# A change to a kernel

A Trainium2 kernel in Tile for eight cores. Each change is traced through the code before it is run; then its result is given, and at the end why.

## The inputs

From the reference program:

~~~python
kernel_name = 'mk_seq_preln_d1_jaxref_r8_8ba3ef'
~~~

The reference program's inputs, by name, type and shape, before any split over the cores:

~~~text
L0_attn_x: bfloat16 [4, 1024, 128]
L0_attn_Wq: bfloat16 [128, 128]
L0_attn_bq: bfloat16 [128]
L0_attn_Wk: bfloat16 [128, 128]
L0_attn_bk: bfloat16 [128]
L0_attn_Wv: bfloat16 [128, 128]
L0_attn_bv: bfloat16 [128]
L0_attn_Wo: bfloat16 [128, 128]
L0_attn_bo: bfloat16 [128]
L0_ffn_Wg: bfloat16 [128, 8]
L0_ffn_Ws1: bfloat16 [128, 256]
L0_ffn_Ws3: bfloat16 [128, 256]
L0_ffn_Ws2: bfloat16 [256, 128]
L0_ffn_We1: bfloat16 [8, 128, 256]
L0_ffn_We3: bfloat16 [8, 128, 256]
L0_ffn_We2: bfloat16 [8, 256, 128]
~~~

## The kernel

This version passes the check below.

~~~python
from contextlib import ExitStack
import ml_dtypes
import numpy as np
from concourse import bass, mybir
BF = mybir.dt.bfloat16
FH = mybir.dt.float16
F32 = mybir.dt.float32
ACT = mybir.ActivationFunctionType
ALU = mybir.AluOpType
ENG = mybir.EngineType
EPS = 1e-5
H, NS = 16, 4
SCALE = 1.0 / float(np.sqrt(8.0))
def input_shard_spec():
    return {"L0_attn_x": (("core_a", "core_b"), None, None)}
def kernel(tc, ins, outs):
    nc = tc.nc
    out = outs[0]
    x = ins["L0_attn_x"]
    par = nc.gpsimd.partition_id() & 1
    par_pe = {}
    k = np.arange(128)[:, None]
    i = np.arange(64)[None, :]
    masks = np.stack([np.where(k <= 2 * i + p, 1.0, 0.0) for p in range(2)], 0).astype(ml_dtypes.bfloat16)
    mask_d = nc.inline_tensor(masks, name="causal_masks")
    hm = np.zeros((128, H, 128), np.float16)
    for h in range(H):
        hm[8 * h : 8 * h + 8, h, :] = 1.0
    hm_d = nc.inline_tensor(hm, name="head_masks")
    eyes = np.stack([np.eye(128, dtype=ml_dtypes.bfloat16).view(np.float16), np.eye(128, dtype=np.float16)], 1)
    id_d = nc.inline_tensor(eyes, name="idents_bf_fh")
    with ExitStack() as st:
        cp = st.enter_context(tc.sbuf_pool(name="const", bufs=1))
        wk = st.enter_context(tc.sbuf_pool(name="work", bufs=2))
        pp = st.enter_context(tc.sbuf_pool(name="probs", bufs=10))
        sm = st.enter_context(tc.sbuf_pool(name="small", bufs=4))
        psS = st.enter_context(tc.psum_pool(name="psS", bufs=3))
        psA = st.enter_context(tc.psum_pool(name="psA", bufs=1))
        tl = st.enter_context(tc.sbuf_pool(name="tail", bufs=8))
        x4 = st.enter_context(tc.sbuf_pool(name="x2", bufs=NS))
        x_sb = cp.tile([128, 8, 128], BF, name="x_sb")
        xv = x[0].rearrange("(s p) d -> p s d", p=128)
        idents = cp.tile([128, 2, 128], FH, name="idents")
        ident, idh = idents[:, 0, :].bitcast(BF), idents[:, 1, :]
        wraw = cp.tile([128, 4, 128], BF, name="wraw")
        bqk = cp.tile([128, 2], BF, name="bqk")
        hmask = cp.tile([128, H, 128], FH, name="hmask")
        bvo = cp.tile([128, 2, 128], BF, name="bvo")
        cmask = cp.tile([128, 64], BF, name="cmask")
        xq = cp.tile([128, NS, 128], BF, name="xq")
        wg = cp.tile([128, 8], BF, name="wg")
        w1 = cp.tile([128, 9, 256], BF, name="w1")
        w3 = cp.tile([128, 9, 256], BF, name="w3")
        w2 = cp.tile([128, 9, 2, 128], BF, name="w2")
        def attn_in(nm):
            return ins["L0_attn_" + nm]
        def ffn_in(nm):
            return ins["L0_ffn_" + nm]
        nc.sync.dma_start(out=x_sb[:, 0:2, :], in_=xv[:, 0:2, :])
        nc.scalar.dma_start(out=idents[:], in_=id_d[:, :, :])
        nc.sync.dma_start(out=wraw[:, 0, :], in_=attn_in("Wq")[:, :])
        nc.scalar.dma_start(out=wraw[:, 1, :], in_=attn_in("Wk")[:, :])
        nc.sync.dma_start(out=x_sb[:, 2:4, :], in_=xv[:, 2:4, :])
        nc.sync.dma_start(out=bqk[:, 0:1], in_=attn_in("bq")[:, None])
        nc.sync.dma_start(out=hmask[:, 0:8, :], in_=hm_d[:, 0:8, :])
        nc.sync.dma_start(out=bqk[:, 1:2], in_=attn_in("bk")[:, None])
        nc.sync.dma_start(out=hmask[:, 8:16, :], in_=hm_d[:, 8:16, :])
        nc.sync.dma_start(out=wraw[:, 2, :], in_=attn_in("Wv")[:, :])
        nc.sync.dma_start(out=bvo[:, 0, :], in_=attn_in("bv")[None, :].to_broadcast([128, 128]))
        nc.sync.dma_start(out=x_sb[:, 4:8, :], in_=xv[:, 4:8, :])
        nc.sync.dma_start(out=wraw[:, 3, :], in_=attn_in("Wo")[:, :])
        nc.sync.dma_start(out=bvo[:, 1, :], in_=attn_in("bo")[None, :].to_broadcast([128, 128]))
        nc.sync.dma_start(out=wg[:], in_=ffn_in("Wg")[:, :])
        nc.sync.dma_start(out=w1[:, 8, :], in_=ffn_in("Ws1")[:, :])
        nc.sync.dma_start(out=w3[:, 8, :], in_=ffn_in("Ws3")[:, :])
        nc.sync.dma_start(out=w2[:, 8], in_=ffn_in("Ws2").rearrange("(c f) d -> f c d", f=128))
        nc.sync.dma_start(out=w1[:, 0:8, :], in_=ffn_in("We1").rearrange("e d f -> d e f"))
        nc.sync.dma_start(out=w3[:, 0:8, :], in_=ffn_in("We3").rearrange("e d f -> d e f"))
        for c in range(2):
            nc.sync.dma_start(out=w2[:, 0:8, c, :], in_=ffn_in("We2").rearrange("e (c f) d -> c f e d", f=128)[c])
        nhalf = cp.tile([128, 8], F32, name="nhalf")
        inv_e = cp.tile([128, 8], F32, name="inv_e")
        aall = cp.tile([128, NS, H, 8], FH, name="aall")
        vaug = cp.tile([128, 8, H, 9], BF, name="vaug")
        bqkf = cp.tile([128, 2], F32, name="bqkf")
        wT = cp.tile([128, 3, 128], BF, name="wT")
        woT = cp.tile([128, 128], FH, name="woT")
        epst = cp.tile([128, 1], F32, name="epst")
        xn = cp.tile([128, 8, 128], FH, name="xn")
        xT = cp.tile([128, 8, 128], FH, name="xT")
        kT = cp.tile([128, 8, 128], FH, name="kT")
        qm = [cp.tile([128, H, 128], FH, name=f"qm{j}") for j in range(NS)]
        mv = cp.tile([128, 8, 2], F32, name="mv")
        rstd = cp.tile([128, 8], F32, name="rstd")
        xb = cp.tile([128, NS, 128], F32, name="xb")
        osb = [cp.tile([128, 128], BF, name=f"osb{j}") for j in range(NS)]
        every = [cp.tile([128, 8, 128], BF, name=f"every{j}") for j in range(NS)]
        xTq = xT[:].rearrange("p s t -> p (s t)").rearrange("p (j i t) -> p j i t", j=NS, t=2)
        sched = ExitStack()
        sched.enter_context(tc.manual_schedule(engines={ENG.PE, ENG.Activation, ENG.DVE, ENG.Pool}))
        qs = {}
        def bn(src, mvt):
            stt = sm.tile([128, 6], F32, name="bnst")
            nc.vector.bn_stats(stt[:], src)
            nc.vector.bn_aggr(mvt, stt[:])
        sts = {}
        def p_stats1(j):
            sts[j] = sm.tile([128, 2, 6], F32, name="bnst2")
            for n in range(2):
                nc.vector.bn_stats(sts[j][:, n, :], x_sb[:, 2 * j + n, :])
        def p_stats2(j):
            for n in range(2):
                nc.vector.bn_aggr(mv[:, 2 * j + n, :], sts[j][:, n, :])
        def p_stats(j):
            p_stats1(j)
            p_stats2(j)
        def p_rstd_pool(j):
            sl = slice(2 * j, 2 * j + 2)
            ve = sm.tile([128, 2], F32, name="ve")
            nc.vector.tensor_scalar_add(ve[:], mv[:, sl, 1], EPS)
            nc.gpsimd.tensor_tensor(rstd[:, sl], ve[:], nhalf[:, 0:2], ALU.pow)
        def p_xn(j, eng):
            for s in (2 * j, 2 * j + 1):
                eng.tensor_scalar(xn[:, s, :], x_sb[:, s, :], mv[:, s, 0:1], rstd[:, s : s + 1], ALU.subtract, ALU.mult)
        def p_slot():
            return psA.tile([128, 512], F32, tag="misc", name="pro")
        def p_xT_mm(j, slot=None):
            pt = (p_slot() if slot is None else slot)[:, 0:128].bitcast(FH).rearrange("p (s t) -> p s t", s=2)
            for s in (2 * j, 2 * j + 1):
                nc.tensor.transpose(pt[:, s - 2 * j, :], xn[:, s, :], idh)
            return pt
        def p_xT_cp(j, pt):
            nc.vector.tensor_copy(xT[:, 2 * j : 2 * j + 2, :], pt)
        def p_qk_mm(j, slot=None):
            pk = (p_slot() if slot is None else slot)
            nc.tensor.matmul(pk[:, 0:128], wT[:, 0, :], xTq[:, j, :, bass.ds(par_pe[0], 1)], start=True, stop=True)
            nc.tensor.matmul(pk[:, 256:512], wT[:, 1, :], xT[:, 2 * j : 2 * j + 2, :], start=True, stop=True)
            return pk
        def p_qk_cp(j, pk):
            q = wk.tile([128, 128], FH, name="q")
            qs[j] = q
            nc.vector.tensor_scalar_add(q[:], pk[:, 0:128], bqkf[:, 0:1])
        def p_kT(j, pk, eng):
            kp = pk[:, 256:512].rearrange("p (s t) -> p s t", s=2)
            kt = kT[:, 2 * j : 2 * j + 2, :]
            if eng is nc.scalar:
                nc.scalar.activation(kt, kp, ACT.Identity, bias=bqkf[:, 1:2])
            else:
                eng.tensor_scalar_add(kt, kp, bqkf[:, 1:2])
        def p_qm(j, eng, h0, n):
            eng.tensor_tensor(qm[j][:, h0 : h0 + n, :], qs[j][:].unsqueeze(1).to_broadcast([128, n, 128]), hmask[:, h0 : h0 + n, :], ALU.mult)
        def p_v_mm(j, slot=None):
            pv_ = (p_slot() if slot is None else slot)[:, 256:512].rearrange("p (s t) -> p s t", s=2)
            for s in (2 * j, 2 * j + 1):
                nc.tensor.matmul(pv_[:, s - 2 * j, :], xT[:, s, :], wT[:, 2, :], start=True, stop=True)
            return pv_
        def p_v_cp(j, pv_):
            for s in (2 * j, 2 * j + 1):
                nc.vector.tensor_tensor(
                    vaug[:, s, :, 0:8],
                    pv_[:, s - 2 * j, :].rearrange("p (h d) -> p h d", h=H),
                    bvo[:, 0, :].rearrange("p (h d) -> p h d", h=H),
                    ALU.add,
                )
        def p_wT_mm(n, slot=None):
            pw = (p_slot() if slot is None else slot)[:, 128:192].bitcast(BF)
            nc.tensor.transpose(pw, wraw[:, n, :], ident)
            return pw
        def p_wT_cp(n, pw):
            nc.vector.tensor_copy(woT[:] if n == 3 else wT[:, n, :], pw)
        units = []
        for j in range(NS):
            order = [2 * j, 2 * j + 1] + list(range(2 * j))
            for kb in order:
                if kb == 2 * j + 1:
                    units.append((j, kb, list(range(16)), 64))
                else:
                    units.append((j, kb, list(range(8)), 0))
                    units.append((j, kb, list(range(8, 16)), 0))
        n_u = len(units)
        s_tiles, p_tiles, pv_t = {}, {}, {}
        last_of = {j: max(u for u in range(n_u) if units[u][0] == j) for j in range(NS)}
        pv_left = {j: sum(len(un[2]) for un in units if un[0] == j) for j in range(NS)}
        pv_first = {j: True for j in range(NS)}
        def e_qk(u):
            j, kb, heads, c0 = units[u]
            n = len(heads)
            s = psS.tile([128, 1024], F32, tag="S", name="S")
            s_tiles[u] = s
            for g in range(2):
                hs = heads[g * n // 2 : (g + 1) * n // 2]
                nc.tensor.matmul(
                    s[:, 512 * g : 512 * (g + 1)], kT[:, kb, :], qm[j][:, hs[0] : hs[-1] + 1, c0:128], start=True, stop=True
                )
        def e_exp(u):
            j, kb, heads, c0 = units[u]
            n, w = len(heads), 128 - c0
            p = pp.tile([128, n, w], BF, tag="P", name="P")
            p_tiles[u] = p
            nc.scalar.activation(p[:], s_tiles.pop(u)[:].rearrange("p (h q) -> p h q", h=n), ACT.Exp, scale=SCALE)
            if kb >= 2 * j:
                for g in range(0, n, 8):
                    ph = p[:, g : g + 8, 0:64]
                    nc.gpsimd.tensor_tensor(ph, ph, cmask[:].unsqueeze(1).to_broadcast([128, 8, 64]), ALU.mult)
        def e_pv(u):
            j, kb, heads, c0 = units[u]
            if j not in pv_t:
                pv_t[j] = psA.tile([128, H, 9], F32, tag="pv", name="pv")
            p = p_tiles.pop(u)
            for a, h in enumerate(heads):
                pv_left[j] -= 1
                nc.tensor.matmul(
                    pv_t[j][c0:128, h, :], p[:, a, :], vaug[:, kb, h, :], start=pv_first[j], stop=pv_left[j] == 0, skip_group_check=True
                )
                pv_first[j] = False
        x1s, x2Ts, ys = {}, {}, {}
        def normalise(j):
            pv = pv_t[j]
            rl = sm.tile([128, H], F32, name="rl")
            return [
                lambda: nc.vector.reciprocal(rl[:], pv[:, :, 8]),
                lambda: nc.vector.tensor_tensor(aall[:, j], pv[:, :, 0:8], rl[:].unsqueeze(2).to_broadcast([128, H, 8]), ALU.mult),
            ]
        gates = {}
        def e_gate(key):
            gates[key][0] -= 1
            if gates[key][0]:
                return
            _, pg, ex = gates.pop(key)
            nc.scalar.activation(ex[:], pg[:, :, 0:2], ACT.Exp, scale=-1.0)
        def g_slot_post(js, tag, last):
            n, j0 = len(js), js[0]
            def bank(shape, dt, name):
                return psA.tile(shape, dt, tag=tag, name=name)
            def small(shape, name):
                return sm.tile(shape, F32, name=name + str(n))
            yield []
            pt = bank([128, n, 128], FH, "pat")
            for i in range(n):
                nc.tensor.transpose(pt[:, i, :], aall[:, j0 + i].rearrange("p h d -> p (h d)"), idh)
            yield None
            aT = wk.tile([128, n, 128], FH, name=f"aT{n}")
            yield [lambda: nc.vector.tensor_copy(aT[:], pt[:])]
            po = bank([128, n, 128], F32, "po")
            for i in range(n):
                nc.tensor.matmul(po[:, i, :], aT[:, i, :], woT[:], start=True, stop=True)
            yield None
            x1 = tl.tile([128, n, 128], F32, name=f"x1_{n}")
            mv2 = small([128, n, 2], "mv2")
            stt = small([128, n, 6], "bnst")
            ve = small([128, n], "ve2")
            for i in range(n):
                x1s[j0 + i] = x1[:, i, :]
            yield (
                [lambda: nc.vector.tensor_tensor(x1[:], po[:], xb[:, j0 : j0 + n, :], ALU.add)]
                + [lambda i=i: nc.vector.bn_stats(stt[:, i, :], x1[:, i, :]) for i in range(n)]
                + [lambda i=i: nc.vector.bn_aggr(mv2[:, i, :], stt[:, i, :]) for i in range(n)]
                + [lambda: nc.vector.tensor_scalar_add(ve[:], mv2[:, :, 1], EPS)]
            )
            r2 = small([128, n], "r2")
            nc.gpsimd.tensor_tensor(r2[:], ve[:], nhalf[:, 0:n], ALU.pow)
            yield None
            if not last:
                yield []
                yield None
            xn2 = wk.tile([128, n, 128], FH, name=f"xn2_{n}")
            yield [
                lambda i=i: nc.vector.tensor_scalar(
                    xn2[:, i, :], x1[:, i, :], mv2[:, i, 0:1], r2[:, i : i + 1], ALU.subtract, ALU.mult
                )
                for i in range(n)
            ]
            pt2 = bank([128, n, 128], FH, "pt2")
            for i in range(n):
                nc.tensor.transpose(pt2[:, i, :], xn2[:, i, :], idh)
            yield None
            x2T = x4.tile([128, n, 9, 128], FH, name=f"x2T{n}")
            for i in range(n):
                x2Ts[j0 + i] = x2T[:, i]
            yield [lambda: nc.vector.tensor_copy(x2T[:, :, 8, :], pt2[:])]
            pg = bank([128, n, 8], F32, "pg")
            for i in range(n):
                nc.tensor.matmul(pg[:, i, :], x2T[:, i, 8, :], wg[:], start=True, stop=True)
            yield None
            ex = small([128, n, 2], "ex")
            m8 = small([128, n, 8], "m8")
            mt = small([128, n, 8], "mt")
            rest = small([128, n, 8], "rest")
            keep = small([128, n, 8], "keep")
            k0 = small([128, n, 8], "k0")
            k1 = small([128, n, 8], "k1")
            den = small([128, n], "den")
            rden = small([128, n], "rden")
            wgt = sm.tile([128, n, 8], FH, name=f"wgt{n}")
            lg = small([128, n, 8], "lg")
            def wide(t, c):
                return t[:, :, c : c + 1].to_broadcast([128, n, 8])
            first = [lambda: nc.vector.tensor_copy(lg[:], pg[:])]
            first += [lambda i=i: nc.vector.max(m8[:, i, :], lg[:, i, :]) for i in range(n)]
            if last:
                first.append(lambda: nc.gpsimd.tensor_tensor(ex[:, 0], inv_e[:, 0:2], m8[:, 0, 0:2], ALU.pow))
            else:
                gates[tag] = [2, m8, ex]
            first += [lambda: nc.vector.memset(mt[:, :, 2:8], 3.0e38), lambda: nc.vector.tensor_copy(mt[:, :, 0:2], m8[:, :, 0:2])]
            first += [lambda i=i: nc.vector.match_replace(rest[:, i, :], mt[:, i, :], lg[:, i, :], -3.0e38) for i in range(n)]
            first += [
                lambda: nc.vector.tensor_tensor(keep[:], lg[:], rest[:], ALU.is_gt),
                lambda: nc.vector.tensor_tensor(k0[:], lg[:], wide(m8, 0), ALU.is_equal),
                lambda: nc.vector.tensor_tensor(k0[:], k0[:], keep[:], ALU.mult),
                lambda: nc.vector.tensor_tensor(k1[:], keep[:], k0[:], ALU.subtract),
            ]
            yield first
            yield None
            if not last:
                yield []
                yield None
            ops = [
                lambda: nc.vector.tensor_scalar(ex[:], ex[:], 1.0e37, 1.0, ALU.min, ALU.add),
                lambda: nc.vector.tensor_tensor(den[:], ex[:, :, 0], ex[:, :, 1], ALU.add),
                lambda: nc.vector.tensor_tensor(k0[:], k0[:], wide(ex, 1), ALU.mult),
                lambda: nc.vector.tensor_tensor(k1[:], k1[:], wide(ex, 0), ALU.mult),
                lambda: nc.vector.reciprocal(rden[:], den[:]),
                lambda: nc.vector.tensor_tensor(k0[:], k0[:], k1[:], ALU.add),
                lambda: nc.vector.tensor_tensor(wgt[:], k0[:], rden[:].unsqueeze(2).to_broadcast([128, n, 8]), ALU.mult),
            ]
            xs = [wk.tile([128, 8, 128], FH, name=f"xs{i}") for i in range(n)]
            def scaled(i, c, eng):
                es = slice(4 * c, 4 * c + 4)
                eng.tensor_tensor(
                    xs[i][:, es, :],
                    xn2[:, i, :].unsqueeze(1).to_broadcast([128, 4, 128]),
                    wgt[:, i, es].unsqueeze(2).to_broadcast([128, 4, 128]),
                    ALU.mult,
                )
            def half(i, c, pt3):
                dst, src = x2T[:, i, 4 * c : 4 * c + 4, :], pt3[:, 4 * c : 4 * c + 4, :]
                if i == 2 or last and c == 1:
                    nc.scalar.copy(dst, src)
                else:
                    nc.vector.tensor_copy(dst, src)
            yield ops
            yield None
            yield [lambda c=c: scaled(0, c, nc.vector) for c in range(2)] + [
                lambda c=c: scaled(1, c, nc.gpsimd) for c in range(2) if n > 1
            ]
            for i in range(n):
                pt3 = bank([128, 8, 128], FH, "pt3")
                for e in range(8):
                    nc.tensor.transpose(pt3[:, e, :], xs[i][:, e, :], idh)
                yield None
                nxt = [lambda c=c: scaled(2, c, nc.vector) for c in range(2)] if i == 0 and n > 2 else []
                yield nxt + [lambda i=i, pt3=pt3, c=c: half(i, c, pt3) for c in range(2)]
            yield None
        def mm_h(o, j, e):
            for f in range(2):
                nc.tensor.matmul(o[:, f, :], w1[:, e, 128 * f : 128 * f + 128], x2Ts[j][:, 8, :], start=True, stop=True)
        def mm_g(o, j, e):
            for f in range(2):
                nc.tensor.matmul(o[:, f, :], w3[:, e, 128 * f : 128 * f + 128], x2Ts[j][:, e, :], start=True, stop=True)
        pairs = [(j, 8) for j in range(NS - 1)] + [(j, e) for j in range(NS - 1) for e in range(8)]
        pairs += [(NS - 1, 8)] + [(NS - 1, e) for e in range(8)]
        jobs = [pairs[i : i + 2] for i in range(0, len(pairs), 2)]
        j_tiles, j_silu, j_prod = {}, {}, {}
        y_left = {j: 9 for j in range(NS)}
        yall = []
        def f_hg(k):
            s = psS.tile([128, 2, 2, 2, 128], F32, tag="S", name="hgw")
            j_tiles[k] = s
            for n, (j, e) in enumerate(jobs[k]):
                mm_h(s[:, 0, n], j, e)
            for n, (j, e) in enumerate(jobs[k]):
                mm_g(s[:, 1, n], j, e)
        def f_silu(k):
            a = tl.tile([128, 2, 2, 128], BF, tag="tsilu", name="tsilu")
            j_silu[k] = a
            nc.scalar.activation(a[:], j_tiles[k][:, 0], ACT.Silu)
        def f_prod(k):
            b = tl.tile([128, 2, 2, 128], BF, tag="tprod", name="tprod")
            j_prod[k] = b
            nc.vector.tensor_tensor(b[:], j_tiles.pop(k)[:, 1], j_silu.pop(k)[:], ALU.mult)
        def f_y(k):
            fresh = not yall
            if fresh:
                yall.append(psA.tile([128, NS, 128], F32, tag="misc", name="yall"))
            b = j_prod.pop(k)
            for n, (j, e) in enumerate(jobs[k]):
                y_left[j] -= 1
                for f in range(2):
                    nc.tensor.matmul(
                        yall[0][:, j, :],
                        b[:, n, f, :],
                        w2[:, e, f, :],
                        start=fresh,
                        stop=f == 1 and not y_left[j],
                        skip_group_check=True,
                    )
                    fresh = False
        def f_out(k):
            for j, e in jobs[k]:
                if e == 7:
                    nc.vector.scalar_tensor_tensor(osb[j][:], yall[0][:, j, :], 1.0 / 3.0, x1s[j], ALU.mult, ALU.add)
                    send(j)
        def phase2():
            tail = [g_slot_post([NS - 1], "pv", True)]
            state["tail"] = "dve"
            n_j = len(jobs)
            for op in normalise(NS - 1):
                op()
            done_y = 0
            k = 0
            while done_y < n_j:
                chain = pe_phase("posts", posts)
                if state["posts"] == "dve" and posts:
                    chain = pe_phase("posts", posts)
                chain3 = pe_phase("tail", tail)
                if state["tail"] == "dve" and tail:
                    chain3 = pe_phase("tail", tail)
                if 2 <= k < n_j:
                    f_hg(k)
                if k < n_j:
                    f_silu(k)
                for op in chain3 + chain:
                    op()
                if k < n_j:
                    f_prod(k)
                if k >= 2 and not posts and done_y <= k - 2:
                    for _ in range(2):
                        if done_y <= k - 2 and done_y < n_j:
                            f_y(done_y)
                            f_out(done_y)
                            done_y += 1
                k += 1
        ov = out.rearrange("b (j p t) d -> j p b t d", j=NS, t=2)
        def send(j):
            inc = cc.remote_dma_broadcast_einops(every[j][:], osb[j][:], remote_sem=cc.sems[j], repeat="R p f -> S p R f")
            cc.wait_inc(cc.sems[j], inc, acquire=[every[j][:]])
            nc.sync.dma_start(out=ov[j], in_=every[j][:].rearrange("p (b t) d -> p b t d", t=2))
        cc = st.enter_context(tc.collective(replica_groups=[list(range(8))], shared_outs=[e[:] for e in every], sems=NS))
        warm = cp.tile([128, 512], FH, name="warm")
        nc.vector.memset(warm[:], 0.0)
        nc.vector.memset(epst[:], EPS)
        nc.gpsimd.memset(nhalf[:], -0.5)
        nc.gpsimd.memset(inv_e[:], float(np.exp(-1.0)))
        nc.gpsimd.dma_start(out=cmask[:], in_=mask_d[bass.ds(par, 1), :, :].rearrange("o k i -> (o k) i"))
        nc.gpsimd.tensor_copy(bqkf[:], bqk[:])
        wps = psA.tile([128, 512], F32, tag="pv", name="wps")
        def warm_up(n, w=512):
            for _ in range(n):
                nc.tensor.matmul(wps[:, 0:w], warm[:, 0:128], warm[:, 0:w], start=True, stop=True)
        warm_up(4)
        par_pe[0] = nc.tensor.partition_id() & 1
        p_stats(0)
        sd = sm.tile([128, 2], F32, name="sd")
        nc.scalar.activation(sd[:], mv[:, 0:2, 1], ACT.Sqrt, bias=epst[:])
        nc.vector.reciprocal(rstd[:, 0:2], sd[:])
        pw = psS.tile([128, 2, 128], BF, tag="S", name="pwqk")
        for n in range(2):
            nc.tensor.transpose(pw[:, n, :], wraw[:, n, :], ident)
        warm_up(3, 128)
        nc.scalar.copy(wT[:, 0:2, :], pw[:])
        nc.scalar.preload_act_table(ACT.Exp)
        p_xn(0, nc.vector)
        pt = p_xT_mm(0)
        warm_up(4, 128)
        p_xT_cp(0, pt)
        p_stats1(1)
        p_stats2(1)
        p_rstd_pool(1)
        nc.gpsimd.memset(vaug[:, :, :, 8:9], 1.0)
        nc.gpsimd.dma_start(
            out=xq[:], in_=x[0].rearrange("(j p t) d -> p j t d", p=128, t=2)[:, :, bass.ds(par, 1), :].rearrange("p j t d -> p j (t d)")
        )
        pk = p_qk_mm(0)
        warm_up(7, 128)
        p_qk_cp(0, pk)
        p_kT(0, pk, nc.scalar)
        p_qm(0, nc.vector, 0, 4)
        p_qm(0, nc.vector, 4, 4)
        e_qk(0)
        p_xn(1, nc.vector)
        pt = p_xT_mm(1)
        p_qm(0, nc.vector, 8, 8)
        e_qk(1)
        p_xT_cp(1, pt)
        pk1 = p_qk_mm(1)
        p_stats(2)
        p_rstd_pool(2)
        p_qk_cp(1, pk1)
        p_qm(1, nc.vector, 0, 4)
        p_qm(1, nc.vector, 4, 4)
        def g_prologue():
            yield []
            yield None
            yield [lambda: p_qm(1, nc.vector, 8, 8)]
            pw = p_wT_mm(2)
            yield None
            yield [lambda: p_wT_cp(2, pw), lambda: p_xn(2, nc.vector)]
            pvp0 = p_v_mm(0)
            yield None
            yield [lambda: p_v_cp(0, pvp0)]
            slot = p_slot()
            pt2 = p_xT_mm(2, slot)
            pvp1 = p_v_mm(1, slot)
            yield None
            yield [lambda: p_xT_cp(2, pt2), lambda: p_v_cp(1, pvp1)]
            pk2 = p_qk_mm(2)
            yield None
            yield [lambda: p_qk_cp(2, pk2), lambda: p_kT(2, pk2, nc.vector), lambda: p_stats1(3)]
            pw = p_wT_mm(3)
            yield None
            yield [lambda: p_qm(2, nc.vector, 0, 4), lambda: p_qm(2, nc.vector, 4, 4), lambda: p_stats2(3), lambda: p_rstd_pool(3)]
            yield None
            yield [lambda: p_wT_cp(3, pw), lambda: p_qm(2, nc.vector, 8, 8)]
            pvp2 = p_v_mm(2)
            yield None
            yield [lambda: p_v_cp(2, pvp2), lambda: p_xn(3, nc.vector)]
            pt3 = p_xT_mm(3)
            yield None
            yield [lambda: p_xT_cp(3, pt3)]
            pk3 = p_qk_mm(3)
            yield None
            yield [lambda: p_qk_cp(3, pk3), lambda: p_kT(3, pk3, nc.vector)]
            pvp3 = p_v_mm(3)
            yield None
            yield [lambda: p_qm(3, nc.vector, 0, 4), lambda: p_qm(3, nc.vector, 4, 4)]
            yield None
            nc.gpsimd.tensor_tensor(xb[:], xq[:], bvo[:, 1, :].unsqueeze(1).to_broadcast([128, NS, 128]), ALU.add)
            yield [lambda: p_v_cp(3, pvp3), lambda: p_qm(3, nc.vector, 8, 8)]
            yield None
        def resume(queue):
            while queue:
                r = next(queue[0], "end")
                if r != "end":
                    return r
                queue.pop(0)
            return None
        def weave(streams):
            streams = [list(x) for x in streams if x]
            while streams:
                for x in streams:
                    x.pop(0)()
                streams = [x for x in streams if x]
        pros, posts = [g_prologue()], []
        pend_pv, fin = [], []
        state = {"pros": "dve", "posts": "dve"}
        def pe_phase(name, queue):
            if state[name] == "pe" and queue:
                resume(queue)
                state[name] = "dve"
                return []
            if queue:
                r = resume(queue)
                if queue:
                    state[name] = "pe"
                return r or []
            return []
        for u in range(n_u):
            e_exp(u)
            if u == 1:
                p_kT(1, pk1, nc.scalar)
            for key in list(gates):
                e_gate(key)
            if u + 2 < n_u:
                e_qk(u + 2)
            streams = [normalise(j) for j in fin]
            if NS - 2 in fin:
                posts.append(g_slot_post(list(range(NS - 1)), "misc", False))
            fin = []
            post_ops = pe_phase("posts", posts)
            if state["posts"] == "dve" and posts:
                post_ops = pe_phase("posts", posts)
            pro_ops = pe_phase("pros", pros)
            if state["pros"] == "dve" and pros:
                pro_ops = pe_phase("pros", pros)
            weave([[f for x in streams for f in x]])
            weave([pro_ops])
            weave([post_ops])
            fresh = any(w >= 0 and units[w][0] != units[u][0] for w in (u - 1, u - 2))
            pend_pv.append((u + (4 if fresh else 3 if u < 3 else 2), u))
            for dl, v in sorted(pend_pv):
                if dl <= u:
                    e_pv(v)
                    pend_pv.remove((dl, v))
                    if pv_left[units[v][0]] == 0 and units[v][0] < NS - 1:
                        fin.append(units[v][0])
            if u == n_u - 2:
                f_hg(0)
        nc.scalar.preload_act_table_set("silu_and_others")
        for dl, v in sorted(pend_pv):
            e_pv(v)
        f_hg(1)
        phase2()
        sched.close()
~~~

## The check

Each version is built for the chip and then run in the instruction-level simulator with its race detector on. The run must end, and the outputs must be finite and agree with the reference within bounds. A version can fail by a data race, a semaphore race, a deadlock, NaN or inf, wrong values, a read of memory that it has not written, or a refusal by the build. The simulator fills memory that was never written with NaN and refuses most reads of bytes that still belong to an earlier tile. Tile gives a tile its slot at its first write; tiles of one tag take their slots in the order in which the code first writes them, while other ready work may be reordered; a deadlock over slots is found when the kernel is built. The race detector takes semaphore waits and drains, with what follows from them, as order. Queue order serves between TensorE's matmuls and transposes, except in the row-tile case below; on another engine it does not order a compute instruction's write after an earlier compute instruction's read, whatever the distance. It also counts as data races, when nothing orders them, two engines on one PSUM bank and 32-partition quadrant, reads included; two matmuls from different row tiles of one tiling mode into one bank and quadrant; and two Pool instructions in which different Q7 cores both read or both write the same 16 partitions, the cores being counted from each operand's start partition. A wait on an engine's compute instruction covers its earlier compute instructions. Most reads of SBUF or PSUM bytes last written under another tensor's name are refused, padding included.

## Change 1, to the kernel above

~~~diff
--- before.py
+++ after.py
@@ -221,7 +221,7 @@
                 lambda: nc.vector.reciprocal(rl[:], pv[:, :, 8]),
                 lambda: nc.vector.tensor_tensor(aall[:, j], pv[:, :, 0:8], rl[:].unsqueeze(2).to_broadcast([128, H, 8]), ALU.mult),
             ]
-        gates = {}
+        gates, wlast = {}, []
         def e_gate(key):
             gates[key][0] -= 1
             if gates[key][0]:
@@ -291,7 +291,7 @@
             k1 = small([128, n, 8], "k1")
             den = small([128, n], "den")
             rden = small([128, n], "rden")
-            wgt = sm.tile([128, n, 8], FH, name=f"wgt{n}")
+            wgt = sm.tile([128, n, 8], F32 if last else FH, name=f"wgt{n}")
             lg = small([128, n, 8], "lg")
             def wide(t, c):
                 return t[:, :, c : c + 1].to_broadcast([128, n, 8])
@@ -317,12 +317,18 @@
             ops = [
                 lambda: nc.vector.tensor_scalar(ex[:], ex[:], 1.0e37, 1.0, ALU.min, ALU.add),
                 lambda: nc.vector.tensor_tensor(den[:], ex[:, :, 0], ex[:, :, 1], ALU.add),
+                *([lambda: nc.vector.tensor_scalar_mul(den[:], den[:], 3.0)] if last else []),
                 lambda: nc.vector.tensor_tensor(k0[:], k0[:], wide(ex, 1), ALU.mult),
                 lambda: nc.vector.tensor_tensor(k1[:], k1[:], wide(ex, 0), ALU.mult),
                 lambda: nc.vector.reciprocal(rden[:], den[:]),
                 lambda: nc.vector.tensor_tensor(k0[:], k0[:], k1[:], ALU.add),
                 lambda: nc.vector.tensor_tensor(wgt[:], k0[:], rden[:].unsqueeze(2).to_broadcast([128, n, 8]), ALU.mult),
             ]
+            if last:
+                wlast.append(wgt)
+                yield ops
+                yield None
+                return
             xs = [wk.tile([128, 8, 128], FH, name=f"xs{i}") for i in range(n)]
             def scaled(i, c, eng):
                 es = slice(4 * c, 4 * c + 4)
@@ -334,35 +340,29 @@
                 )
             def half(i, c, pt3):
                 dst, src = x2T[:, i, 4 * c : 4 * c + 4, :], pt3[:, 4 * c : 4 * c + 4, :]
-                if i == 2 or last and c == 1:
-                    nc.scalar.copy(dst, src)
-                else:
-                    nc.vector.tensor_copy(dst, src)
+                nc.vector.tensor_copy(dst, src)
             yield ops
             yield None
             yield [lambda c=c: scaled(0, c, nc.vector) for c in range(2)] + [
-                lambda c=c: scaled(1, c, nc.gpsimd) for c in range(2) if n > 1
+                lambda i=i, c=c: scaled(i, c, nc.gpsimd) for i in range(1, n) for c in range(2)
             ]
             for i in range(n):
                 pt3 = bank([128, 8, 128], FH, "pt3")
                 for e in range(8):
                     nc.tensor.transpose(pt3[:, e, :], xs[i][:, e, :], idh)
                 yield None
-                nxt = [lambda c=c: scaled(2, c, nc.vector) for c in range(2)] if i == 0 and n > 2 else []
-                yield nxt + [lambda i=i, pt3=pt3, c=c: half(i, c, pt3) for c in range(2)]
+                yield [lambda i=i, pt3=pt3, c=c: half(i, c, pt3) for c in range(2)]
             yield None
         def mm_h(o, j, e):
             for f in range(2):
                 nc.tensor.matmul(o[:, f, :], w1[:, e, 128 * f : 128 * f + 128], x2Ts[j][:, 8, :], start=True, stop=True)
         def mm_g(o, j, e):
             for f in range(2):
-                nc.tensor.matmul(o[:, f, :], w3[:, e, 128 * f : 128 * f + 128], x2Ts[j][:, e, :], start=True, stop=True)
+                nc.tensor.matmul(o[:, f, :], w3[:, e, 128 * f : 128 * f + 128], x2Ts[j][:, 8 if j == NS - 1 else e, :], start=True, stop=True)
         pairs = [(j, 8) for j in range(NS - 1)] + [(j, e) for j in range(NS - 1) for e in range(8)]
         pairs += [(NS - 1, 8)] + [(NS - 1, e) for e in range(8)]
         jobs = [pairs[i : i + 2] for i in range(0, len(pairs), 2)]
         j_tiles, j_silu, j_prod = {}, {}, {}
-        y_left = {j: 9 for j in range(NS)}
-        yall = []
         def f_hg(k):
             s = psS.tile([128, 2, 2, 2, 128], F32, tag="S", name="hgw")
             j_tiles[k] = s
@@ -377,29 +377,57 @@
         def f_prod(k):
             b = tl.tile([128, 2, 2, 128], BF, tag="tprod", name="tprod")
             j_prod[k] = b
-            nc.vector.tensor_tensor(b[:], j_tiles.pop(k)[:, 1], j_silu.pop(k)[:], ALU.mult)
+            if k in on_pool:
+                gs = tl.tile([128, 2, 2, 128], BF, tag="tgate", name="tgate")
+                nc.scalar.copy(gs[:], j_tiles.pop(k)[:, 1])
+                nc.gpsimd.tensor_tensor(b[:], gs[:], j_silu.pop(k)[:], ALU.mult)
+            else:
+                nc.vector.tensor_tensor(b[:], j_tiles.pop(k)[:, 1], j_silu.pop(k)[:], ALU.mult)
+        def y_at(j, e):
+            if j < NS - 1 or e == 8:
+                if "all" not in y_t:
+                    y_t["all"] = psA.tile([128, NS, 128], F32, tag="misc", name="yall")
+                return "all", y_t["all"][:, j, :]
+            key = e // 4
+            if key not in y_t:
+                y_t[key] = (psS.tile([128, 8, 128], F32, tag="S", name="ylast") if key else psA.tile([128, 4, 128], F32, tag="pv", name="ylast"))
+            return key, y_t[key][:, e % 4, :]
         def f_y(k):
-            fresh = not yall
-            if fresh:
-                yall.append(psA.tile([128, NS, 128], F32, tag="misc", name="yall"))
             b = j_prod.pop(k)
             for n, (j, e) in enumerate(jobs[k]):
-                y_left[j] -= 1
+                key, dst = y_at(j, e)
+                y_left[key] -= 1
                 for f in range(2):
                     nc.tensor.matmul(
-                        yall[0][:, j, :],
+                        dst,
                         b[:, n, f, :],
                         w2[:, e, f, :],
-                        start=fresh,
-                        stop=f == 1 and not y_left[j],
+                        start=key not in y_open,
+                        stop=f == 1 and not y_left[key],
                         skip_group_check=True,
                     )
-                    fresh = False
+                    y_open.add(key)
+        acc = {}
         def f_out(k):
             for j, e in jobs[k]:
-                if e == 7:
-                    nc.vector.scalar_tensor_tensor(osb[j][:], yall[0][:, j, :], 1.0 / 3.0, x1s[j], ALU.mult, ALU.add)
+                if j < NS - 1 and e == 7:
+                    nc.vector.scalar_tensor_tensor(osb[j][:], y_t["all"][:, j, :], 1.0 / 3.0, x1s[j], ALU.mult, ALU.add)
                     send(j)
+                elif j == NS - 1:
+                    src = y_at(j, e)[1]
+                    prev = x1s[j] if e == 8 else acc[0][:]
+                    sc = 1.0 / 3.0 if e == 8 else wlast[0][:, 0, e : e + 1]
+                    if e == 7:
+                        dst = osb[j]
+                    else:
+                        dst = tl.tile([128, 128], F32, tag="acc", name="acc")
+                    acc[0] = dst
+                    nc.vector.scalar_tensor_tensor(dst[:], src, sc, prev, ALU.mult, ALU.add)
+                    if e == 7:
+                        send(j)
+        y_t, y_open = {}, set()
+        y_left = {"all": sum(j < NS - 1 or e == 8 for j, e in pairs), 0: 4, 1: 4}
+        on_pool = {4, 6, 8, 10, 12, 14}
         def phase2():
             tail = [g_slot_post([NS - 1], "pv", True)]
             state["tail"] = "dve"
@@ -409,26 +437,27 @@
             done_y = 0
             k = 0
             while done_y < n_j:
-                chain = pe_phase("posts", posts)
-                if state["posts"] == "dve" and posts:
-                    chain = pe_phase("posts", posts)
+                chain = []
                 chain3 = pe_phase("tail", tail)
                 if state["tail"] == "dve" and tail:
                     chain3 = pe_phase("tail", tail)
                 if 2 <= k < n_j:
                     f_hg(k)
+                if k in (1, 3, 5) or k > 5:
+                    chain = pe_phase("posts", posts)
+                    if state["posts"] == "dve" and posts:
+                        chain = pe_phase("posts", posts)
                 if k < n_j:
                     f_silu(k)
                 for op in chain3 + chain:
                     op()
                 if k < n_j:
                     f_prod(k)
-                if k >= 2 and not posts and done_y <= k - 2:
-                    for _ in range(2):
-                        if done_y <= k - 2 and done_y < n_j:
-                            f_y(done_y)
-                            f_out(done_y)
-                            done_y += 1
+                for _ in range(2):
+                    if not posts and done_y < n_j and done_y <= k - (3 if done_y in on_pool and k < n_j else 2):
+                        f_y(done_y)
+                        f_out(done_y)
+                        done_y += 1
                 k += 1
         ov = out.rearrange("b (j p t) d -> j p b t d", j=NS, t=2)
         def send(j):
@@ -588,6 +617,10 @@
         nc.scalar.preload_act_table_set("silu_and_others")
         for dl, v in sorted(pend_pv):
             e_pv(v)
+            if v == n_u - 2:
+                pe_phase("posts", posts)
         f_hg(1)
+        for op in pe_phase("posts", posts):
+            op()
         phase2()
         sched.close()
~~~

### Trace

1. The diff, hunk by hunk.
- `gates, wlast`: a new Python list.
- `wgt`: F32 when `last` (tag `wgt1`, pool `small`).
- `ops`: `den` times 3 when `last`, then `wlast.append(wgt)`, `yield ops`, `yield None`, `return`. The last chunk therefore has no `xs`, no `pt3`, and no x2T slots 0..7.
- `half` runs on DVE only; `scaled` for i = 1, 2 runs on Pool.
- `mm_g`: j = 3 reads x2T slot 8.
- `f_prod`: jobs 4, 6, ..., 14 go through an ACT copy to `tgate` and a Pool multiply.
- `y_at`, `f_y`, `f_out`: keys "all" (tag misc), 0 (tag pv), 1 (tag S); new SBUF tag `acc`.
- `phase2`: the posts calls move and the f_y condition changes.
- Tail of the loop: two extra `pe_phase("posts")` calls, and the first discards its result.

2. Unit counts. j=0 gives u 0..2, j=1 gives 3..9, j=2 gives 10..20, j=3 gives 21..35, so n_u = 36. Unit 20 has deadline 22, so `fin=[2]` after u=22 and the posts generator is appended at u=23.

3. Does the discarded `pe_phase("posts", posts)` lose DVE work? At u=23 the generator yields the first `[]` and the state is "pe". From u=24 each trip takes one None and one list:
- 24: pat, aT copy.
- 25: po, x1 and statistics.
- 26: r2, `[]`.
- 27: xn2.
- 28: pt2, x2T slot 8.
- 29: pg, `first`, and the gate is set to 2.
- 30: `[]`, gate 1.
- 31: gate 0 issues Exp, then `ops`.
- 32: `scaled`.
- 33, 34, 35: pt3 for i = 0, 1, 2, each with its `half`.

At loop end the state is "pe". The pending entries are (36,34) and (37,35), so `v == n_u - 2` does occur. That call takes the PE branch and meets the final `yield None`, leaving nothing to discard. The call after `f_hg(1)` meets the end and pops the queue. `posts` is empty when phase2 begins.

4. Reads of x2T by jobs 0 and 1. `f_hg(0)` at u=34 reads slot 8 of j=0 and 1, filled at u=28. `f_hg(1)` has pairs (2,8) and (0,0); slot 0 of j=0 comes from the `half` at u=33. Both writers precede in code. `scaled` at u=32 binds `i=i, c=c`, so Pool fills xs1 and xs2 in full before their transposes at u=34 and 35.

5. Tail generator in phase2:
- k=0: `[]`.
- k=1: pat, aT.
- k=2: po, x1.
- k=3: r2, xn2.
- k=4: pt2, x2T slot 8.
- k=5: pg, `first`, and the Pool `pow` into ex.
- k=6: None, `wlast.append`, `ops`.
- k=7: None, then the end.

Could `wlast[0]` be indexed while the list is empty? Its first use is the f_out of job 14, dated in step 6.

6. Jobs: 36 pairs make 18. Job 13 is (2,7),(3,8); 14 is (3,0),(3,1); 15 is (3,2),(3,3); 16 is (3,4),(3,5); 17 is (3,6),(3,7). Under the new condition, y(0) is at k=2, y(1) at 3, y(2) at 4 and y(3) at 5. Job 4 needs 4 <= k-3, so k=7, where 5 <= 5 also fires. Then 6,7 at k=9; 8,9 at 11; 10,11 at 13; 12,13 at 15; 14,15 at 17; 16 at 18; 17 at 19. The loop ends, and `wlast` has been filled since k=6.

7. Slots.
- Misc: "all" is first written at k=2. Its predecessor pt3 (i=2) is read by DVE copies already emitted at u=35.
- Pv: key 0 is first written at k=17. The predecessor is the tail's pg, whose only reader is the `lg` copy at k=5; the early `return` means no later pv tile competes.
- S: key 1 is first written at k=18, after hgw 17 at k=17. With three slots it needs hgw 15 released, and `f_prod(15)` read that at k=15. None of the three waits leads to an instruction behind it in PE order.

8. Banks. Key 0 is 4*128*4 = 2048 bytes, one bank. Key 1 is 4096 bytes, the two-bank size of S, and `e % 4` keeps every output in its first bank. `start=key not in y_open` is True once per key. By the Trainium skill's PSUM page that clears the whole bank's bits over the written quadrants; M=128 covers all four. Later columns find clear bits and overwrite at f=0, then add at f=1. Nothing issues a second start in the bank.

9. Stop flags. `y_left["all"]` = 27 + 1 = 28, reaching zero at (3,8) in job 13. osb[0] is read at job 5, before any stop on "all"; keys 0 and 1 are also read before their stop. The PSUM page says last_mm has no effect and allows a synchronised mid-group read, and the calls carry `skip_group_check=True`. Tile orders the DVE read against PE writes of the same bank within a tensor, so the alternation of f_out reads and f_y writes is not a bank conflict.

10. Arithmetic. Formerly the gate branch took x times wgt, and y was divided by 3. The gate is linear in x, so scaling the expert's output by wgt is the same. `den` times 3 makes `wgt` carry the third; at most about 2e37 * 3 = 6e37, inside fp32. The shared expert keeps 1/3. y has tokens on partitions (lhsT is `b`, with tokens in its columns), and `wlast[0][:, 0, e:e+1]` is [128,1] per token, F32. The chain starts from x1s[3] at e=8, then adds e = 0..7 in order, the last into BF `osb[3]`, followed by `send(3)`. All eight experts and the shared one are counted once.

11. x2T1 slots 0..7 are never written now. Are they read? `mm_h` uses slot 8, and `mm_g` for j=3 uses 8 by `8 if j == NS - 1 else e`. No other reader of x2Ts exists.

12. Pool products. ACT reads PSUM `[:, 1]` into BF `gs`; Pool sees only `gs`, the silu tile and `b`, all SBUF and all of one shape. `f_silu(k)` precedes the copy on ACT, and PE's f_y(k) is emitted at least three trips later. Copy is filler in every table set, by the ScalarE page. The extra bf16 rounding is the same grade as `b` itself.

13. DVE operands: `scalar_tensor_tensor` has one PSUM input, one SBUF input and an SBUF scalar, all starting at partition 0. Names: `y_t`, `y_open`, `y_left` and `on_pool` are bound before phase2 is called, and no use of `yall` as a list remains.

14. Space: tgate adds 8*1024 bytes and acc 8*512, 12 KiB in all. Const is about 62 KiB, work 17, probs 20, tail 44, x2 36, small about 6: near 186 KiB against about 208. The margin exceeds 5 KiB.

15. Weighing. No slot cycle, unwritten read or miscount appears. The riskiest new access is the DVE read of an expert's columns in a bank whose group is still open, closed by the single `start=key not in y_open` per bank and Tile's same-bank ordering. What remains is a builder or simulator check on reads before stop, which the printed lines do not suggest. The forecast is that the version will pass.

Verdict before the run: it passes the check (chance of passing: 85 in 100).

### Result

The version passed the check.

## Why change 1 passed

A near version read memory that it had not written, or went out of bounds:

~~~text
concourse.bass_interp.WorkerFailure: Worker process crashed during simulation: 1 (exit code 1), 8 (exit code 1)
Worker 1 raised RuntimeError: Attempt to read data for sbuf tensor x2T1_1064 (id: 134) accessed memory that's uninitialized
(The other workers' errors are in this exception's `raised`, and on stderr.)
~~~

From that version to this one:

~~~diff
--- before.py
+++ after.py
@@ -359,5 +359,5 @@
         def mm_g(o, j, e):
             for f in range(2):
-                nc.tensor.matmul(o[:, f, :], w3[:, e, 128 * f : 128 * f + 128], x2Ts[j][:, e, :], start=True, stop=True)
+                nc.tensor.matmul(o[:, f, :], w3[:, e, 128 * f : 128 * f + 128], x2Ts[j][:, 8 if j == NS - 1 else e, :], start=True, stop=True)
         pairs = [(j, 8) for j in range(NS - 1)] + [(j, e) for j in range(NS - 1) for e in range(8)]
         pairs += [(NS - 1, 8)] + [(NS - 1, e) for e in range(8)]
~~~

The place most easily broken is the last chunk's `x2T`. With `last` set, the generator does `wlast.append(wgt)`, yields `ops` and returns. The transposes into `pt3` and the copies by `half` therefore never run. Of the nine slots of `x2T1`, only slot 8 is written, by `x2T[:, :, 8, :]`.

`mm_h` always reads slot 8. `mm_g` would read slot `e`, so job 14, with pairs (3,0) and (3,1), would read slots 0 and 1. The index `8 if j == NS - 1 else e` sends all nine j=3 gate products to slot 8.

The near version differs only in that index, `e` alone. Its run stopped with "sbuf tensor x2T1_1064 ... uninitialized", and `x2T1` is the n=1 chunk's tile. The message names no reader, but the version that passed differs only in the slot that `mm_g` reads, so the refused read is `mm_g`'s. The deciding rule, that memory never written may as a rule not be read, comes from the check and the message. In the kernel before the change, `half` filled slots 0 to 7 before those reads.

The values hold because the gate branch is linear: the weight moves to `wlast[0][:, 0, e : e + 1]` on each expert's output, and `den` times 3.0 supplies the third.

On a chip. No chip run of this version is shown, and a pass in the simulator leaves that open.

The trace in hindsight. Step 11 decided it: it asked whether slots 0..7, now unwritten, are read, and closed the question with the very index that the near version lacks. Step 10 showed that the moved weight keeps the value. Recounted: 36 units, 36 pairs in 18 jobs, 28 for "all", y(4) and y(5) at k=7, y(14) and y(15) at k=17, and `wlast` filled at k=6. Step 15 ranked the read of a bank still in mid-group as riskiest; the run settles its doubt about a builder or simulator check on reads before stop, for this code only. No step rested on left-out lines.

To carry over. When a change drops the producer of some slots of a tile for one case, list every reader of that tile and evaluate its index for that case, checking that it lands only on slots still written.
